# A change to a kernel

A Trainium2 kernel in raw Bass. Each change is traced through the code before it is run; then its result is given, and at the end why.

## The kernel

This version passes the check below. Parts that the changes do not touch are left out, as marked.

~~~python
import math
from contextlib import ExitStack
import concourse.bass as bass
from concourse import mybir
F32 = mybir.dt.float32
ALU = mybir.AluOpType
ACT = mybir.ActivationFunctionType
AX = mybir.AxisListType
P = 128
N = 1354
T = (N + P - 1) // P
NP = T * P
BANK = 512
CHUNKS = [(0, 512), (512, 512), (1024, N - 1024)]
PCHUNKS = [(0, 512), (512, 512), (1024, NP - 1024)]
GROUPS = [(0, 4), (4, 8), (8, T)]
# ... lines 17 to 19 left out
MASKED3 = -1e9
# ... lines 21 to 29 left out
        self.ps = ctx.enter_context(nc.psum_tensor("psum", [P, 8, BANK], F32))
        def sb(name, shape):
            return ctx.enter_context(nc.sbuf_tensor(name, shape, F32))
# ... lines 33 to 35 left out
        self.ident = sb("ident", [P, P])
# ... lines 37 to 40 left out
    def sems(self, *names):
        return [self.sem(n) for n in names]
# ... lines 43 to 46 left out
    def banks(self, first, count, columns):
        return self.ps[:, first:first + count, :].rearrange("p b c -> p (b c)")[:, 0:columns]
class Chain:
    def __init__(self, nc, engine, sem):
        self.nc, self.engine, self.sem, self.count = nc, engine, sem, 0
    def link(self, ins):
        self.mark(ins)
        self.engine.wait_ge(self.sem, self.count)
    def mark(self, ins):
        self.count += 1
        ins.then_inc(self.sem, 1)
# ... lines 58 to 78 left out
def turn_tiles(pe, core, src, turned, first_bank=0):
# ... lines 80 to 85 left out
def layernorm_stage(core, name, affine=None):
# ... lines 87 to 92 left out
        steps, var_ready, root_ready, n_ready, turned, nf_ready, loaded = core.sems(
            *[f"{name}_{s}" for s in ("steps", "var_ready", "root_ready", "n_ready", "turned", "nf_ready", "affine")])
# ... lines 95 to 109 left out
            def _(sp):
                if affine is not None:
                    for i in range(2):
                        sp.dma_start(gain[:, i:i + 1], affine[i]).then_inc(loaded, 16)
# ... lines 114 to 127 left out
            def _(pe):
                pe.wait_ge(n_ready, 1)
                turn_tiles(pe, core, core.n, turned)
# ... lines 131 to 137 left out
def router_stage(core, name, experts, wr, bias, b_out, comb, second_softmax, add_n, extra, feats, nodes):
    nc = core.nc
    cols = experts + extra
    with ExitStack() as ctx:
        def sb(n, shape):
            return ctx.enter_context(nc.sbuf_tensor(f"{name}_{n}", shape, F32))
# ... lines 144 to 148 left out
        m1, m2, d, e2, w1, w2, sm, rs = [sb(f"st{i}", [P, T]) for i in range(8)]
        loaded, logits, steps, exp_in, exp_out, comb_ready, turned, combt_ready, biased = core.sems(
            *[f"{name}_{s}" for s in ("loaded", "logits", "rsteps", "exp_in", "exp_out", "comb_ready",
                                      "comb_turned", "combt_ready", "bias_out")])
# ... lines 153 to 159 left out
            def _(sp):
                for dst, src in loads:
                    sp.dma_start(dst, src).then_inc(loaded, 16)
# ... lines 163 to 233 left out
def ffn_stage(core, name, experts, parts, func, w1, b1, w2, comb, feats):
# ... lines 235 to 237 left out
    with ExitStack() as ctx:
        def sb(n, shape):
            return ctx.enter_context(nc.sbuf_tensor(f"{name}_{n}", shape, F32))
# ... lines 241 to 260 left out
            def _(sp):
                for e in range(experts):
                    if e >= 2:
                        sp.wait_ge(y_made, 3 * (e - 1))
                    sp.dma_start(w1s[:, e % 2], w1[e].rearrange("p (c k) -> p c k", k=P)).then_inc(w_in[e % 2], 16)
                    sp.dma_start(w2s[:, e % 2], w2[e]).then_inc(w_in[e % 2], 16)
                    sp.dma_start(b1s[:, e % 2], b1[e]).then_inc(w_in[e % 2], 16)
# ... lines 268 to 321 left out
def deep_ffn_stage(core, name, experts, w1, b1, w2, b2, w3, comb, feats):
    nc = core.nc
    with ExitStack() as ctx:
        def sb(n, shape):
            return ctx.enter_context(nc.sbuf_tensor(f"{name}_{n}", shape, F32))
# ... lines 327 to 329 left out
        loaded, h1_made, h1_kept, h2_made, h2_kept, y_made, y_added = core.sems(
            *[f"{name}_{s}" for s in ("loaded", "h1_made", "h1_kept", "h2_made", "h2_kept", "y_made", "y_added")])
        loads = [(w1s, w1), (w2s, w2), (w3s, w3), (b1s, b1), (b2s, b2)]
        HB, YB = 0, 4
        order = [(1, 0)]
# ... lines 335 to 339 left out
            def _(sp):
                for dst, src in loads:
                    sp.dma_start(dst[:], src).then_inc(loaded, 16)
# ... lines 343 to 406 left out
def wait(engine, sem, value):
    if not isinstance(value, int) or value > 0:
        engine.wait_ge(sem, value)
class Items:
    def __init__(self, heads):
        self.heads, self.count = heads, heads * T
# ... lines 413 to 432 left out
class Mixing:
    TURN, OUT = 3, 6
    def __init__(self, core, ctx, name, items, values, width, out, out_width, source=None):
        nc = self.nc = core.nc
        self.core, self.items, self.values, self.width = core, items, values, width
        self.out, self.out_width = out, out_width
        if source is None:
            self.probs = ctx.enter_context(nc.sbuf_tensor(f"{name}_probs", [P, 2, NP], F32))
# ... lines 441 to 482 left out
    loaded, made, kept, node_made, node_kept = core.sems(
        *[f"{name}_{s}" for s in ("loaded", "made", "kept", "node_made", "node_kept")])
    with nc.Block() as block:
        @block.sync
        def _(sp):
            for dst, src in loads:
                sp.dma_start(dst, src).then_inc(loaded, 16)
# ... lines 490 to 528 left out
def graph_attention(core, name, heads, slope, adj, w_dram, bias_dram, a_src, a_dst, out, sums, unlinked, self_loops):
# ... lines 530 to 532 left out
    with ExitStack() as ctx:
        def sb(n, shape):
            return ctx.enter_context(nc.sbuf_tensor(f"{name}_{n}", shape, F32))
# ... lines 536 to 539 left out
        dst = sb("dst", [P, heads, N])
        src, src_sl = sb("src", [P, T * heads]), sb("src_sl", [P, T * heads])
        other = sb("other", [P, P])
        slots = 2 if heads == 1 else 1
        links = sb("links", [P, slots, NP])
        mask = sb("mask", [P, NP])
        masked, soft = sb("masked", [P, 2, N]), sb("soft", [P, 2, N])
        row_max = sb("row_max", [P, 2])
# ... lines 548 to 559 left out
        adj_in = core.sems(*[f"{name}_adj_in{i}" for i in range(slots)])
# ... lines 561 to 665 left out
def four_head_attention(core, h, out, sums):
    nc = core.nc
    name, heads, slope = "g1", 4, 0.2
# ... lines 669 to 674 left out
    with ExitStack() as ctx:
        def sb(n, shape, stack=ctx):
            return stack.enter_context(nc.sbuf_tensor(f"{name}_{n}", shape, F32))
# ... lines 678 to 681 left out
        src, dst_node, dst_slope = [sb(n, [P, T * heads]) for n in ("src", "dst_node", "dst_slope")]
        row_max, score_max = sb("row_max", [P, T * heads]), sb("score_max", [P, T * heads])
# ... lines 684 to 693 left out
        adj_in = [adj_in0, adj_in1]
        with ExitStack() as first:
            hf, tmp = sb("hf", [P, NP], first), sb("tmp", [P, T, P], first)
            tmp2 = sb("tmp2", [P, T, P], first)
            dst = sb("dst", [P, heads, N], first)
            links, mask = sb("links", [P, 2, NP], first), sb("mask", [P, 2, NP], first)
# ... lines 700 to 719 left out
                def _(pool):
                    for t in range(T):
                        pool.wait_ge(adj_in[t % 2], 16 * (t // 2 + 1))
                        wait(pool, maxed, heads * (t - 1))
                        nc.gpsimd.tensor_scalar(mask[:, t % 2, :], links[:, t % 2, :], 0.0, MASKED, ALU.is_le,
                                                ALU.mult).then_inc(mask_made, 1)
# ... lines 726 to 785 left out
        upper, lower = sb("upper", [P, slots, N]), sb("lower", [P, slots, N])
# ... lines 787 to 795 left out
        with nc.Block() as block:
# ... lines 797 to 833 left out
            def _(act):
# ... lines 835 to 852 left out
                for k, (hd, j) in enumerate(items):
# ... lines 854 to 857 left out
                    for i, (dest, bias) in enumerate(((upper, dst_node), (lower, dst_slope))):
                        at = j * heads + hd
                        nc.scalar.activation(dest[0:m, k % slots, :], shift_rep[0:m, hd % 2, i, :], ACT.Exp,
                                             bias=bias[0:m, at:at + 1]).then_inc(exp_made, 1)
# ... lines 862 to 904 left out
def gat_norm_stage(core, name, heads, out, sums, gain_dram, shift_dram):
    nc = core.nc
    with ExitStack() as ctx:
        def sb(n, shape):
            return ctx.enter_context(nc.sbuf_tensor(f"{name}_{n}", shape, F32))
        centred, square, stats = sb("centred", [P, T, P]), sb("square", [P, T, P]), sb("stats", [P, 6, T])
        gain, shift, inv = sb("gain", [P, P]), sb("shift", [P, P]), sb("inv", [P, T * heads])
        steps, loaded, var_ready, root_ready, n_ready = core.sems(
# ... lines 913 to 915 left out
            def _(sp):
                sp.dma_start(gain[:], gain_dram.partition_broadcast(P)).then_inc(loaded, 16)
                sp.dma_start(shift[:], shift_dram.partition_broadcast(P)).then_inc(loaded, 16)
            @block.scalar
            def _(act):
                act.wait_ge(var_ready, 1)
                nc.scalar.activation(stats[:, 3, :], stats[:, 2, :], ACT.Sqrt).then_inc(root_ready, 1)
# ... lines 923 to 936 left out
def gat_sigmoid_stage(core, name, out, sums):
    nc = core.nc
    with ExitStack() as ctx:
        inv = ctx.enter_context(nc.sbuf_tensor(f"{name}_inv", [P, T], F32))
        steps, ratio_ready, exp_ready = core.sems(*[f"{name}_{s}" for s in ("steps", "ratio_ready", "exp_ready")])
        with nc.Block() as block:
            @block.vector
            def _(dve):
                chain = Chain(nc, dve, steps)
                chain.link(nc.vector.reciprocal(inv[:], sums))
                nc.vector.tensor_tensor(out, out, per_node(inv[:]), ALU.mult).then_inc(ratio_ready, 1)
                dve.wait_ge(exp_ready, 1)
                chain.link(nc.vector.tensor_scalar(out, out, 1.0, None, ALU.add))
                chain.link(nc.vector.reciprocal(out, out))
                chain.link(nc.vector.tensor_tensor(core.x[:], core.x[:], out, ALU.add))
            @block.scalar
            def _(act):
                act.wait_ge(ratio_ready, 1)
                nc.scalar.activation(out, out, ACT.Exp, scale=-1.0).then_inc(exp_ready, 1)
def gat_layer(core, h, layer):
    nc = core.nc
    heads = 4 if layer == 1 else 1
    name = f"g{layer}"
    with ExitStack() as ctx:
# ... lines 961 to 965 left out
        else:
            s = h["g2_s"]
            graph_attention(core, name, heads, 0.01, h["adj"], h["g2_w"], h["g2_b"], s[0:P], s[P:2 * P], out, sums,
                            ALU.is_equal, True)
            gat_sigmoid_stage(core, "g2s", out[:], sums[:])
def masked_attention(core, h):
    nc = core.nc
    name, heads = "g3", 4
# ... lines 974 to 978 left out
    bf16 = mybir.dt.bfloat16
    items = [(hd, j) for hd in range(heads) for j in range(T)]
    def depth(j):
        return P if j < T - 1 else last
    def group(g):
        return slice(g * dh, (g + 1) * dh)
    def side_groups(hd):
        return (hd + 1) % heads, (hd + 2) % heads
    with ExitStack() as ctx:
        def sb(n, shape, stack=ctx, dtype=F32):
            return stack.enter_context(nc.sbuf_tensor(f"{name}_{n}", shape, dtype))
        w, wo = sb("w", [P, 3, P]), sb("wo", [dv, heads, P + 1])
        qk_bias, v_bias, o_bias, gb = sb("qk_bias", [P, 2]), sb("v_bias", [P, P]), sb("o_bias", [P, P]), sb("gb", [P, 1])
        values = sb("values", [P, T, heads, dv])
        q_main, k_main, q_side, k_side = [sb(n, [P, heads, NP], dtype=bf16)
                                          for n in ("q_main", "k_main", "q_side", "k_side")]
        row_max = sb("row_max", [P, T, heads])
# ... lines 996 to 1010 stand in the diff
                           (qk_bias[:, 0:1], b[0:P].unsqueeze(1)), (qk_bias[:, 1:2], b[P:2 * P].unsqueeze(1)),
                           (v_bias[:], b[2 * P:3 * P].partition_broadcast(P)),
                           (o_bias[:], h["g3_bo"].partition_broadcast(P)),
# ... lines 1014 to 1038 stand in the diff
                    nc.gpsimd.memset(k_side[:], 1.0).then_inc(cleared, 1)
                    nc.gpsimd.memset(max_parts[:], 0.0).then_inc(cleared, 1)
                @block.scalar
                def _(act):
                    nc.scalar.activation(q[:], q[:], ACT.Copy, scale=float(dh) ** -0.5).then_inc(split, 1)
                    act.wait_ge(split, 1)
                    nc.scalar.activation(parts[0][0][:], q[:], ACT.Copy).then_inc(parted, 1)
                    nc.scalar.activation(parts[1][0][:], kf[:], ACT.Copy).then_inc(parted, 1)
                    for i in range(2):
                        act.wait_ge(split, 2 + i)
                        nc.scalar.activation(parts[i][1][:], rest[i][:], ACT.Copy).then_inc(parted, 1)
                @block.vector
                def _(dve):
                    for i, src in enumerate((q, kf)):
                        dve.wait_ge(parted, 1 + i)
                        nc.vector.tensor_tensor(rest[i][:], src[:], parts[i][0][:], ALU.subtract).then_inc(split, 1)
                    nc.vector.memset(values[:, :, :, dh:dv], 1.0).then_inc(set_up, 1)
                    nc.vector.tensor_copy(values[:, :, :, 0:dh],
                                          v[:].rearrange("p t (h d) -> p t h d", h=heads)).then_inc(set_up, 1)
                    nc.vector.memset(wo[dh:dv, :, :], 0.0).then_inc(set_up, 1)
                    nc.vector.memset(wo[0:dh, :, P:P + 1], 0.0).then_inc(set_up, 1)
                    dve.wait_ge(set_up, 4)
                    nc.vector.memset(wo[dh:dv, :, P:P + 1], 1.0).then_inc(set_up, 1)
# ... lines 1062 to 1140 stand in the diff
        (max_turned, max_set, made, added, probs_ready, mixed, out_kept, ready, projected, taken,
         final) = core.sems(*[f"{name}_{s}" for s in (
             "max_turned", "max_set", "turned_scores", "added", "probs_ready", "mixed", "out_kept", "ready", "projected",
             "taken", "final")])
        with nc.Block() as block:
            @block.tensor
            def _(pe):
                for g, (a, e) in enumerate(GROUPS):
                    for t in range(a, e):
                        mm = nc.tensor.transpose(core.ps[:, out_bank + g, (t - a) * P:(t - a + 1) * P],
                                                 max_parts[:, t].rearrange("p h d -> p (h d)"), core.ident[:])
                    mm.then_inc(max_turned, 1)
                def score(k):
                    hd, j = items[k]
                    if j == 0:
                        pe.wait_ge(max_set, 3 * (hd + 1))
                    for c, (a, wd) in enumerate(CHUNKS):
                        u = 3 * k + c
                        wait(pe, added, u + 1 - score_banks)
                        for left, right in ((k_main, q_main), (k_side, q_side)):
                            mm = nc.tensor.matmul(core.ps[0:depth(j), u % score_banks, 0:wd],
                                                  left[:, hd, j * P:j * P + depth(j)], right[:, hd, a:a + wd],
                                                  start=(left is k_main), stop=(left is k_side))
# ... lines 1164 to 1198 left out
            def _(dve):
                nc.vector.memset(out_t[:, :, N:NP], 1.0).then_inc(ready, 1)
                for k, (hd, j) in enumerate(items):
                    m = depth(j)
                    wait(dve, mixed, k + 1 - slots)
                    for c, (a, wd) in enumerate(CHUNKS):
                        u = 3 * k + c
                        dve.wait_ge(made, u + 1)
                        nc.vector.tensor_tensor(scores[0:m, k % slots, a:a + wd],
                                                core.ps[0:m, u % score_banks, 0:wd], bias_t[0:m, j, a:a + wd],
                                                ALU.add).then_inc(added, 1)
        with nc.Block() as block:
            units = [(pair, t) for pair in range(heads // 2) for t in range(T)]
            @block.tensor
            def _(pe):
                for u, (pair, t) in enumerate(units):
                    wait(pe, taken, u - 7)
                    for i in range(2):
                        mm = nc.tensor.matmul(core.ps[:, u % 8, i * (P + 1):(i + 1) * (P + 1)],
                                              out_t[:, 2 * pair + i, t * P:(t + 1) * P], wo[:, 2 * pair + i, :],
                                              start=True, stop=True)
                    mm.then_inc(projected, 1)
            @block.vector
# ... lines 1222 to 1286 stand in the diff
                    nc.scalar.activation(probs[:, t, 0:N], s, ACT.Exp, bias=neg_max[:, t:t + 1],
# ... lines 1288 to 1296 stand in the diff
                                            negate=True).then_inc(maxed, 1)
def top_p_stage(core, name, halvings, rounds, probs, sums, adj_t, xf, spread, xa, mixed_xa):
    nc = core.nc
    all_rounds = -(-N // 8)
    last = N - (T - 1) * P
    items = Items(1)
    with ExitStack() as ctx:
        def sb(n, shape, dtype=F32):
            return ctx.enter_context(nc.sbuf_tensor(f"{name}_{n}", shape, dtype))
        low, middle, mass, room, flags = [sb(n, [P, T]) for n in ("low", "middle", "mass", "room", "flags")]
        below = sb("below", [P, T, NP])
        ratio = sb("ratio", [P, halvings])
        product = sb("product", [P, 2, N])
        largest, keep = sb("largest", [P, T, 8]), sb("keep", [P, T, 8])
        before = sb("before", [P, T, 9])
# ... lines 1312 to 1317 left out
        steps, set_up, a_in0, a_in1, mixed, spread_kept = core.sems(
            *[f"{name}_{s}" for s in ("steps", "set_up", "a_in0", "a_in1", "mixed", "spread_kept")])
        halved = core.sems(*[f"{name}_halved{i}" for i in range(len(PARTS))])
        general = core.sems(*[f"{name}_general{i}" for i in range(len(PARTS))])
        a_in = [a_in0, a_in1]
        with nc.Block() as block:
            @block.sync
            def _(sp):
                for t in range(T):
                    wait(sp, mixed, t - 1)
                    sp.dma_start(block_in[:, t % 2], adj_t[t]).then_inc(a_in[t % 2], 16)
# ... lines 1329 to 1356 left out
            def _(dve):
# ... lines 1358 to 1368 left out
                def select(a, b, halved, general):
# ... lines 1370 to 1373 left out
                        def link(ins, behind=0):
                            at[0] += 1
                            ins.then_inc(halved, 1)
                            dve.wait_ge(halved, i * per + at[0] - behind)
# ... lines 1378 to 1390 left out
                    for t in tiles:
                        ins = nc.vector.scalar_tensor_tensor(out=below[:, t, 0:N], in0=probs[:, t, 0:N],
# ... lines 1393 to 1425 left out
                    with dve.If(sum(still_open[1:], still_open[0]) > 0):
                        with dve.Fori(0, all_rounds - rounds) as i:
                            at = [0]
                            per_round = 2 * (b - a) + 2 + 2 * 11
                            def link(ins):
                                ins.then_inc(general, 1)
                                dve.wait_ge(general, i * per_round + at[0] + 1)
                                nc.vector.tensor_copy(pause[:, 1:2], pause[:, 0:1]).then_inc(general, 1)
                                at[0] += 2
                            def mark(ins):
                                ins.then_inc(general, 1)
                                at[0] += 1
# ... lines 1438 to 1444 left out
def update_stage(core, name, z, xa, xf, mixed_xa, spread, u1, u2, xaf):
    nc = core.nc
    with ExitStack() as ctx:
        def sb(n, shape):
            return ctx.enter_context(nc.sbuf_tensor(f"{name}_{n}", shape, F32))
        w1, w2, xff = sb("w1", [P, P]), sb("w2", [P, P]), sb("xff", [P, NP])
        inv = sb("inv", [P, T])
        loaded, steps, mixed_ready, turned, kept, z_made = core.sems(
# ... lines 1453 to 1455 left out
            def _(sp):
                sp.dma_start(w1[:], u1).then_inc(loaded, 16)
                sp.dma_start(w2[:], u2).then_inc(loaded, 16)
# ... lines 1459 to 1488 left out
            def _(act):
                for i, dst in enumerate((xaf, xff)):
                    for g, (a, w) in enumerate(PCHUNKS):
                        act.wait_ge(turned, 3 * i + g + 1)
                        nc.scalar.activation(dst[:, a:a + w], core.banks(3 * i + g, 1, w), ACT.Copy).then_inc(kept, 1)
def propagation_layer(core, h):
    nc = core.nc
    with ExitStack() as ctx:
        def sb(n, shape):
            return ctx.enter_context(nc.sbuf_tensor(f"g0_{n}", shape, F32))
        z = sb("z", [P, T, P])
        with ExitStack() as inner:
            def sbi(n, shape):
                return inner.enter_context(nc.sbuf_tensor(f"g0_{n}", shape, F32))
# ... lines 1503 to 1508 left out
                def _(dve):
                    nc.vector.memset(xa[:, :, P:P + 1], 1.0).then_inc(started, 1)
                    nc.vector.memset(xf[:, :, P:P + 1], 1.0).then_inc(started, 1)
                    nc.vector.memset(probs[:, :, N:NP], 0.0).then_inc(started, 1)
                    nc.vector.tensor_copy(z[:], core.n[:]).then_inc(started, 1)
                    nc.vector.tensor_copy(xa[:, :, 0:P], core.n[:]).then_inc(started, 1)
                    nc.vector.tensor_copy(xf[:, :, 0:P], core.n[:]).then_inc(started, 1)
# ... lines 1516 to 1522 left out
def load_stage(core, x, identity):
    nc = core.nc
    loaded, cleared = core.sems("x_loaded", "x_cleared")
    with nc.Block() as block:
        @block.vector
        def _(dve):
            nc.vector.memset(core.x[:, T - 1, :], 0.0).then_inc(cleared, 1)
        @block.sync
        def _(sp):
            full = (T - 1) * P
            sp.dma_start(core.x[:, 0:T - 1, :], x[0:full, :].rearrange("(t p) d -> p t d", p=P)).then_inc(loaded, 16)
            sp.dma_start(core.ident[:], identity).then_inc(loaded, 16)
            sp.wait_ge(cleared, 1)
            sp.dma_start(core.x[0:N - full, T - 1, :], x[full:N, :]).then_inc(loaded, 16)
            sp.wait_ge(loaded, 48)
# ... lines 1538 to 1542 left out
        def _(sp):
            full = (T - 1) * P
            sp.dma_start(out[0:full, :].rearrange("(t p) d -> p t d", p=P), core.x[:, 0:T - 1, :]).then_inc(stored, 16)
            sp.dma_start(out[full:N, :], core.x[0:N - full, T - 1, :]).then_inc(stored, 16)
            sp.wait_ge(stored, 32)
def program(nc, h, out, only=None):
    with ExitStack() as ctx:
        core = Core(nc, ctx)
# ... lines 1551 to 1590 left out
def kernel(**inputs):
# ... lines 1592 to 1595 left out
    adj = np.zeros((NP, NP), np.float32)
# ... lines 1597 to 1645 left out
~~~

## The check

Each version is built for the chip and then run in the instruction-level simulator with its race detector on. The run must end, and the outputs must be finite and agree with the reference within bounds. A version can fail by a data race, a semaphore race, a deadlock, NaN or inf, wrong values, a read of memory that it has not written, or a refusal by the build. The simulator fills memory that was never written with NaN and refuses most reads of bytes that still belong to an earlier tile.

## Change 1, to the kernel above

~~~diff
--- before.py
+++ after.py
@@ -996,15 +996,16 @@
         max_parts = sb("max_parts", [P, T, heads, dh])
         bias_t = sb("bias_t", [P, T, NP])
         b = h["g3_b"]
-        (wo_ready, split, parted, moved, cleared, set_up, adj_in0, adj_in1, edge_made, bias_made, bias_turned,
-         bias_kept, scored, maxed, steps, third_parts) = core.sems(*[f"{name}_{s}" for s in (
-             "wo_ready", "split", "parted", "moved", "cleared", "set_up", "adj_in0", "adj_in1", "edge_made",
-             "bias_made", "bias_turned", "bias_kept", "scored", "maxed", "steps", "third_parts")])
+        (copied, split, parted, moved, cleared, set_up, adj_in0, adj_in1, edge_made, bias_made, bias_turned,
+         bias_kept, scored, maxed, steps) = core.sems(*[f"{name}_{s}" for s in (
+             "copied", "split", "parted", "moved", "cleared", "set_up", "adj_in0", "adj_in1", "edge_made",
+             "bias_made", "bias_turned", "bias_kept", "scored", "maxed", "steps")])
         adj_in = [adj_in0, adj_in1]
+        second = ctx.enter_context(ExitStack())
+        parts = [[sb(f"part{i}{p}", [P, NP], second, bf16) for p in range(3)] for i in range(2)]
         with ExitStack() as first:
             q, kf, v = sb("q", [P, NP], first), sb("k", [P, NP], first), sb("v", [P, T, P], first)
             rest = [sb(f"rest{i}", [P, NP], first) for i in range(2)]
-            parts = [[sb(f"part{i}{p}", [P, NP], first, bf16) for p in range(3)] for i in range(2)]
             project_stage(core, name, core.nf,
                           [(w[:], h["g3_w"].rearrange("p (c k) -> p c k", k=P)),
                            (wo[0:dh, :, 0:P], h["g3_wo"].rearrange("(h d) c -> d h c", d=dh)),
@@ -1014,25 +1015,7 @@
                            (gb[:], h["g3_gb"].partition_broadcast(P))],
                           [(q, w[:, 0, :], 1.0, qk_bias[:, 0:1]), (kf, w[:, 1, :], 1.0, qk_bias[:, 1:2])],
                           [(v, w[:, 2, :], v_bias[:])])
-            moves = []
-            for hd in range(heads):
-                s1, s2 = side_groups(hd)
-                moves += [(1, q_main, hd, 0, 0, 0), (1, q_main, hd, 1, 0, 0), (2, k_main, hd, 0, 1, 0),
-                          (2, k_main, hd, 2, 1, 0), (3, q_main, hd, 2, 0, 1), (3, q_main, hd, 3, 0, 1),
-                          (4, k_main, hd, 1, 1, 1), (4, k_main, hd, 3, 1, 1), (1, q_side, hd, s1, 0, 0),
-                          (2, k_side, hd, s2, 1, 0), (5, q_side, hd, s2, 0, 2), (6, k_side, hd, s1, 1, 2)]
-            moves.sort(key=lambda m: (m[0], m[2]))
             with nc.Block() as block:
-                @block.sync
-                def _(sp):
-                    sp.wait_ge(cleared, 2)
-                    for ready, dest, hd, g, i, p in moves:
-                        if ready <= 4:
-                            sp.wait_ge(parted, ready)
-                        else:
-                            sp.wait_ge(third_parts, ready - 4)
-                        sp.dma_start(dest[group(g), hd, :], parts[i][p][group(hd), :]).then_inc(moved, 16)
-                    sp.wait_ge(moved, 16 * len(moves))
                 @block.gpsimd
                 def _(pool):
                     nc.gpsimd.memset(q_side[:], 0.0).then_inc(cleared, 1)
@@ -1062,79 +1045,94 @@
                     for i in range(2):
                         dve.wait_ge(parted, 3 + i)
                         nc.vector.tensor_tensor(parts[i][2][:], rest[i][:], parts[i][1][:],
-                                                ALU.subtract).then_inc(third_parts, 1)
-        with ExitStack() as second:
-            links, edge, bias = [sb(n, [P, 2, NP], second) for n in ("links", "edge", "bias")]
-            biased = sb("biased", [P, 2, N], second)
-            max_rest = sb("max_rest", [P, T, heads], second)
-            max_high = sb("max_high", [P, 2, T, heads], second, bf16)
-            with nc.Block() as block:
-                @block.sync
-                def _(sp):
-                    for t in range(T):
-                        wait(sp, bias_made, t - 1)
-                        sp.dma_start(links[:, t % 2, :], h["adj"][t * P:(t + 1) * P, :]).then_inc(adj_in[t % 2], 16)
-                @block.gpsimd
-                def _(pool):
-                    for t in range(T):
-                        pool.wait_ge(adj_in[t % 2], 16 * (t // 2 + 1))
-                        wait(pool, bias_made, t - 1)
-                        nc.gpsimd.tensor_scalar(edge[:, t % 2, :], links[:, t % 2, :], 0.0, MASKED3, ALU.is_equal,
-                                                ALU.mult).then_inc(edge_made, 1)
-                @block.tensor
-                def _(pe):
-                    for t in range(T):
-                        for hd in range(heads):
-                            k = t * heads + hd
-                            wait(pe, maxed, k - 1)
-                            for left, right in ((q_main, k_main), (q_side, k_side)):
-                                for c, (a, wd) in enumerate(CHUNKS):
-                                    mm = nc.tensor.matmul(core.ps[:, 3 * (k % 2) + c, 0:wd],
-                                                          left[:, hd, t * P:(t + 1) * P], right[:, hd, a:a + wd],
-                                                          start=(left is q_main), stop=(left is q_side))
-                            mm.then_inc(scored, 1)
-                        pe.wait_ge(bias_made, t + 1)
-                        for g, (a, e) in enumerate(GROUPS):
-                            u = 3 * t + g
-                            wait(pe, bias_kept, u - 1)
-                            for j in range(a, e):
-                                mm = nc.tensor.transpose(core.ps[:, 6 + u % 2, (j - a) * P:(j - a + 1) * P],
-                                                         bias[:, t % 2, j * P:(j + 1) * P], core.ident[:])
-                            mm.then_inc(bias_turned, 1)
-                @block.scalar
-                def _(act):
-                    for t in range(T):
-                        for g, (a, e) in enumerate(GROUPS):
-                            u = 3 * t + g
-                            act.wait_ge(bias_turned, u + 1)
-                            y = core.banks(6 + u % 2, 1, (e - a) * P).rearrange("p (t c) -> p t c", c=P)
-                            nc.scalar.activation(bias_t[:, a:e, t * P:(t + 1) * P], y, ACT.Copy).then_inc(bias_kept, 1)
-                @block.vector
-                def _(dve):
-                    for t in range(T):
-                        dve.wait_ge(edge_made, t + 1)
-                        wait(dve, bias_turned, 3 * (t - 1))
-                        wait(dve, maxed, heads * t)
-                        nc.vector.scalar_tensor_tensor(out=bias[:, t % 2, :], in0=links[:, t % 2, :],
-                                                       scalar=gb[:, 0:1], in1=edge[:, t % 2, :], op0=ALU.mult,
-                                                       op1=ALU.add).then_inc(bias_made, 1)
-                        dve.wait_ge(bias_made, t + 1)
-                        for hd in range(heads):
-                            k = t * heads + hd
-                            dve.wait_ge(scored, k + 1)
-                            wait(dve, maxed, k - 1)
-                            nc.vector.tensor_tensor_reduce(biased[:, k % 2, :], core.banks(3 * (k % 2), 3, N),
-                                                           bias[:, t % 2, 0:N], 1.0, -3e38, ALU.add, ALU.max,
-                                                           row_max[:, t, hd:hd + 1]).then_inc(maxed, 1)
-                    dve.wait_ge(maxed, heads * T)
-                    chain = Chain(nc, dve, steps)
-                    part = [max_parts[:, :, :, p] for p in range(3)]
-                    chain.link(nc.vector.tensor_scalar(max_rest[:], row_max[:], -1.0, None, ALU.mult))
-                    for p in range(2):
-                        chain.link(nc.vector.tensor_copy(max_high[:, p], max_rest[:]))
-                        chain.mark(nc.vector.tensor_copy(part[p], max_high[:, p]))
-                        chain.link(nc.vector.tensor_tensor(max_rest[:], max_rest[:], max_high[:, p], ALU.subtract))
-                    chain.link(nc.vector.tensor_copy(part[2], max_rest[:]))
+                                                ALU.subtract).then_inc(set_up, 1)
+        moves = []
+        for dest, i, order in ((q_main, 0, (0, 0, 1, 1)), (k_main, 1, (0, 1, 0, 1))):
+            moves += [(dest[group(g), hd, :], parts[i][p][group(hd), :])
+                      for hd in range(heads) for g, p in enumerate(order)]
+        for hd in range(heads):
+            s1, s2 = side_groups(hd)
+            moves += [(dest[group(g), hd, :], parts[i][p][group(hd), :])
+                      for dest, g, i, p in ((q_side, s1, 0, 0), (k_side, s1, 1, 2), (q_side, s2, 0, 2), (k_side, s2, 1, 0))]
+        by_dve, by_dma = moves[:26], moves[26:]
+        links, edge, bias = [sb(n, [P, 2, NP], second) for n in ("links", "edge", "bias")]
+        biased = sb("biased", [P, 2, N], second)
+        max_rest = sb("max_rest", [P, T, heads], second)
+        max_high = sb("max_high", [P, 2, T, heads], second, bf16)
+        with nc.Block() as block:
+            @block.sync
+            def _(sp):
+                for t in range(T):
+                    wait(sp, bias_made, t - 1)
+                    sp.dma_start(links[:, t % 2, :], h["adj"][t * P:(t + 1) * P, :]).then_inc(adj_in[t % 2], 16)
+            @block.gpsimd
+            def _(pool):
+                for t in range(T):
+                    pool.wait_ge(adj_in[t % 2], 16 * (t // 2 + 1))
+                    wait(pool, bias_made, t - 1)
+                    nc.gpsimd.tensor_scalar(edge[:, t % 2, :], links[:, t % 2, :], 0.0, MASKED3, ALU.is_equal,
+                                            ALU.mult).then_inc(edge_made, 1)
+            @block.tensor
+            def _(pe):
+                pe.wait_ge(moved, 16 * len(by_dma))
+                pe.wait_ge(copied, len(by_dve))
+                for t in range(T):
+                    for hd in range(heads):
+                        k = t * heads + hd
+                        wait(pe, maxed, k - 1)
+                        for left, right in ((q_main, k_main), (q_side, k_side)):
+                            for c, (a, wd) in enumerate(CHUNKS):
+                                mm = nc.tensor.matmul(core.ps[:, 3 * (k % 2) + c, 0:wd],
+                                                      left[:, hd, t * P:(t + 1) * P], right[:, hd, a:a + wd],
+                                                      start=(left is q_main), stop=(left is q_side))
+                        mm.then_inc(scored, 1)
+                    pe.wait_ge(bias_made, t + 1)
+                    for g, (a, e) in enumerate(GROUPS):
+                        u = 3 * t + g
+                        wait(pe, bias_kept, u - 1)
+                        for j in range(a, e):
+                            mm = nc.tensor.transpose(core.ps[:, 6 + u % 2, (j - a) * P:(j - a + 1) * P],
+                                                     bias[:, t % 2, j * P:(j + 1) * P], core.ident[:])
+                        mm.then_inc(bias_turned, 1)
+            @block.scalar
+            def _(act):
+                for dest, src in by_dma:
+                    act.dma_start(dest, src).then_inc(moved, 16)
+                for t in range(T):
+                    for g, (a, e) in enumerate(GROUPS):
+                        u = 3 * t + g
+                        act.wait_ge(bias_turned, u + 1)
+                        y = core.banks(6 + u % 2, 1, (e - a) * P).rearrange("p (t c) -> p t c", c=P)
+                        nc.scalar.activation(bias_t[:, a:e, t * P:(t + 1) * P], y, ACT.Copy).then_inc(bias_kept, 1)
+            @block.vector
+            def _(dve):
+                for dest, src in by_dve:
+                    nc.vector.tensor_copy(dest, src).then_inc(copied, 1)
+                for t in range(T):
+                    dve.wait_ge(edge_made, t + 1)
+                    wait(dve, bias_turned, 3 * (t - 1))
+                    wait(dve, maxed, heads * t)
+                    nc.vector.scalar_tensor_tensor(out=bias[:, t % 2, :], in0=links[:, t % 2, :],
+                                                   scalar=gb[:, 0:1], in1=edge[:, t % 2, :], op0=ALU.mult,
+                                                   op1=ALU.add).then_inc(bias_made, 1)
+                    dve.wait_ge(bias_made, t + 1)
+                    for hd in range(heads):
+                        k = t * heads + hd
+                        dve.wait_ge(scored, k + 1)
+                        wait(dve, maxed, k - 1)
+                        nc.vector.tensor_tensor_reduce(biased[:, k % 2, :], core.banks(3 * (k % 2), 3, N),
+                                                       bias[:, t % 2, 0:N], 1.0, -3e38, ALU.add, ALU.max,
+                                                       row_max[:, t, hd:hd + 1]).then_inc(maxed, 1)
+                dve.wait_ge(maxed, heads * T)
+                chain = Chain(nc, dve, steps)
+                part = [max_parts[:, :, :, p] for p in range(3)]
+                chain.link(nc.vector.tensor_scalar(max_rest[:], row_max[:], -1.0, None, ALU.mult))
+                for p in range(2):
+                    chain.link(nc.vector.tensor_copy(max_high[:, p], max_rest[:]))
+                    chain.mark(nc.vector.tensor_copy(part[p], max_high[:, p]))
+                    chain.link(nc.vector.tensor_tensor(max_rest[:], max_rest[:], max_high[:, p], ALU.subtract))
+                chain.link(nc.vector.tensor_copy(part[2], max_rest[:]))
+        second.close()
         scores = sb("scores", [P, slots, N])
         out_t = sb("out_t", [dv, heads, NP])
         inv = sb("inv", [P, 2, T, 2])
@@ -1222,65 +1220,86 @@
             def _(dve):
                 chain = Chain(nc, dve, final)
                 chain.link(nc.vector.tensor_tensor(core.x[:], core.x[:], over_tiles(o_bias[:]), ALU.add))
+                def add(u, i):
+                    pair, t = units[u]
+                    dve.wait_ge(final, chain.count - (i == 1 and u + 1 < len(units)))
+                    ins = nc.vector.scalar_tensor_tensor(out=core.x[:, t, :],
+                                                         in0=core.ps[:, u % 8, i * (P + 1):i * (P + 1) + P],
+                                                         scalar=inv[:, pair, t, i:i + 1], in1=core.x[:, t, :],
+                                                         op0=ALU.mult, op1=ALU.add)
+                    if i == 0:
+                        chain.mark(ins)
+                    else:
+                        ins.then_inc(taken, 1)
                 for u, (pair, t) in enumerate(units):
                     dve.wait_ge(projected, u + 1)
+                    if pair:
+                        dve.wait_ge(taken, u - T + 1)
                     y = core.ps[:, u % 8, 0:2 * (P + 1)].rearrange("p (i c) -> p i c", c=P + 1)
-                    chain.link(nc.vector.reciprocal(inv[:, pair, t, :], y[:, :, P]))
-                    for i in range(2):
-                        ins = nc.vector.scalar_tensor_tensor(out=core.x[:, t, :], in0=y[:, i, 0:P],
-                                                             scalar=inv[:, pair, t, i:i + 1], in1=core.x[:, t, :],
-                                                             op0=ALU.mult, op1=ALU.add)
-                        if i == 0:
-                            chain.link(ins)
-                        else:
-                            ins.then_inc(taken, 1)
-                            dve.wait_ge(taken, u + 1)
+                    chain.mark(nc.vector.reciprocal(inv[:, pair, t, :], y[:, :, P]))
+                    if u >= 1:
+                        add(u - 1, 1)
+                    add(u, 0)
+                add(len(units) - 1, 1)
 def scores_stage(core, name, feats, w, probs, sums):
     nc = core.nc
     da = w["w1"].shape[1]
+    bf16 = mybir.dt.bfloat16
+    lower, upper = slice(0, da), slice(da, 2 * da)
     with ExitStack() as ctx:
-        def sb(n, shape):
-            return ctx.enter_context(nc.sbuf_tensor(f"{name}_{n}", shape, F32))
-        w1, w2, w3 = sb("w1", [P, da]), sb("w2", [da, da]), sb("w3", [P, da])
-        low, q, kf = sb("low", [da, NP]), sb("q", [da, NP]), sb("k", [da, NP])
+        def sb(n, shape, dtype=F32):
+            return ctx.enter_context(nc.sbuf_tensor(f"{name}_{n}", shape, dtype))
+        w1, w2, w3 = sb("w1", [P, da]), sb("w2", [da, 2, da]), sb("w3", [P, 2, da])
+        low = sb("low", [da, NP])
+        rest_q, rest_k = sb("rest_q", [P, NP]), sb("rest_k", [P, NP])
+        q1, q2, q13, k12, k2, k31 = [sb(n, [P, NP], bf16) for n in ("q1", "q2", "q13", "k12", "k2", "k31")]
         neg_max = sb("neg_max", [P, T])
-        loaded, low_made, q_made, k_made, low_kept, q_kept, k_kept, scored, maxed, shifted, done = core.sems(
-            *[f"{name}_{s}" for s in ("loaded", "low_made", "q_made", "k_made", "low_kept", "q_kept", "k_kept",
-                                      "scored", "maxed", "shifted", "done")])
+        loaded, low_made, q_made, k_made, low_kept, q_parts, k_parts, rests, stacked, scored, maxed, done = core.sems(
+            *[f"{name}_{s}" for s in ("loaded", "low_made", "q_made", "k_made", "low_kept", "q_parts", "k_parts",
+                                      "rests", "stacked", "scored", "maxed", "done")])
         with nc.Block() as block:
             @block.sync
             def _(sp):
-                for dst, src in ((w1, w["w1"]), (w2, w["w2"]), (w3, w["w3"])):
-                    sp.dma_start(dst[:], src).then_inc(loaded, 16)
+                sp.dma_start(w1[:], w["w1"]).then_inc(loaded, 16)
+                for i in range(2):
+                    sp.dma_start(w2[:, i, :], w["w2"]).then_inc(loaded, 16)
+                    sp.dma_start(w3[:, i, :], w["w3"]).then_inc(loaded, 16)
             @block.tensor
             def _(pe):
-                pe.wait_ge(loaded, 48)
+                pe.wait_ge(loaded, 80)
                 for j, (a, c) in enumerate(PCHUNKS):
                     nc.tensor.matmul(core.ps[0:da, j, 0:c], w1[:], feats[:, a:a + c], start=True,
                                      stop=True).then_inc(low_made, 1)
                 for j, (a, c) in enumerate(PCHUNKS):
-                    nc.tensor.matmul(core.ps[0:da, 3 + j, 0:c], w3[:], feats[:, a:a + c], start=True,
-                                     stop=True).then_inc(k_made, 1)
+                    mm = nc.tensor.matmul(core.ps[:, 3 + j, 0:c], w3[:].rearrange("p i d -> p (i d)"),
+                                          feats[:, a:a + c], start=True, stop=True)
+                mm.then_inc(k_made, 1)
                 for j, (a, c) in enumerate(PCHUNKS):
                     pe.wait_ge(low_kept, j + 1)
-                    nc.tensor.matmul(core.ps[0:da, j, 0:c], w2[:], low[:, a:a + c], start=True,
-                                     stop=True).then_inc(q_made, 1)
-                pe.wait_ge(q_kept, 3)
-                pe.wait_ge(k_kept, 3)
+                    mm = nc.tensor.matmul(core.ps[:, j, 0:c], w2[:].rearrange("p i d -> p (i d)"),
+                                          low[:, a:a + c], start=True, stop=True)
+                mm.then_inc(q_made, 1)
+                pe.wait_ge(stacked, 5)
                 for t in range(T):
                     wait(pe, done, t - 1)
-                    for j, (a, c) in enumerate(CHUNKS):
-                        mm = nc.tensor.matmul(core.ps[:, 3 * (t % 2) + j, 0:c], q[:, t * P:(t + 1) * P],
-                                              kf[:, a:a + c], start=True, stop=True)
+                    for left, right in ((q1, k12), (q2, k12), (q13, k31)):
+                        for j, (a, c) in enumerate(CHUNKS):
+                            mm = nc.tensor.matmul(core.ps[:, 3 * (t % 2) + j, 0:c], left[:, t * P:(t + 1) * P],
+                                                  right[:, a:a + c], start=(left is q1), stop=(left is q13))
                     mm.then_inc(scored, 1)
             @block.scalar
             def _(act):
                 for j, (a, c) in enumerate(PCHUNKS):
                     act.wait_ge(low_made, j + 1)
                     nc.scalar.activation(low[:, a:a + c], core.ps[0:da, j, 0:c], ACT.Copy).then_inc(low_kept, 1)
-                for j, (a, c) in enumerate(PCHUNKS):
-                    act.wait_ge(q_made, j + 1)
-                    nc.scalar.activation(q[:, a:a + c], core.ps[0:da, j, 0:c], ACT.Copy).then_inc(q_kept, 1)
+                act.wait_ge(k_made, 1)
+                nc.scalar.activation(k12[:], core.banks(3, 3, NP), ACT.Copy).then_inc(k_parts, 1)
+                act.wait_ge(q_made, 1)
+                nc.scalar.activation(q1[:], core.banks(0, 3, NP), ACT.Copy).then_inc(q_parts, 1)
+                act.wait_ge(rests, 1)
+                nc.scalar.activation(k2[:], rest_k[:], ACT.Copy).then_inc(k_parts, 1)
+                act.wait_ge(rests, 2)
+                nc.scalar.activation(q2[:], rest_q[:], ACT.Copy).then_inc(q_parts, 1)
                 for t in range(T):
                     act.wait_ge(maxed, t + 1)
                     s = core.banks(3 * (t % 2), 3, N)
@@ -1288,9 +1307,21 @@
                                          accum_out=sums[:, t:t + 1]).then_inc(done, 1)
             @block.vector
             def _(dve):
-                for j, (a, c) in enumerate(PCHUNKS):
-                    dve.wait_ge(k_made, j + 1)
-                    nc.vector.tensor_copy(kf[:, a:a + c], core.ps[0:da, 3 + j, 0:c]).then_inc(k_kept, 1)
+                dve.wait_ge(k_parts, 1)
+                nc.vector.tensor_tensor(rest_k[:], core.banks(3, 3, NP), k12[:], ALU.subtract).then_inc(rests, 1)
+                nc.vector.tensor_copy(k31[upper, :], k12[upper, :]).then_inc(stacked, 1)
+                dve.wait_ge(q_parts, 1)
+                nc.vector.tensor_tensor(rest_q[:], core.banks(0, 3, NP), q1[:], ALU.subtract).then_inc(rests, 1)
+                nc.vector.tensor_copy(q13[lower, :], q1[lower, :]).then_inc(stacked, 1)
+                dve.wait_ge(k_parts, 2)
+                nc.vector.tensor_tensor(k31[lower, :], rest_k[lower, :], k2[lower, :],
+                                        ALU.subtract).then_inc(stacked, 1)
+                dve.wait_ge(rests, 1)
+                dve.wait_ge(stacked, 1)
+                nc.vector.tensor_copy(k12[upper, :], k2[upper, :]).then_inc(stacked, 1)
+                dve.wait_ge(q_parts, 2)
+                nc.vector.tensor_tensor(q13[upper, :], rest_q[upper, :], q2[upper, :],
+                                        ALU.subtract).then_inc(stacked, 1)
                 for t in range(T):
                     dve.wait_ge(scored, t + 1)
                     nc.vector.tensor_reduce(neg_max[:, t:t + 1], core.banks(3 * (t % 2), 3, N), AX.X, ALU.max,
~~~

### Trace

1. The diff in order.
 - Semaphores in `masked_attention`: `wo_ready` and `third_parts` go, `copied` arrives.
 - `parts` (six bf16 `[P, NP]`) moves from `first` to a new stack `second`.
 - The sync engine's DMA moves leave the first block, with waits on `cleared`, `parted` and `third_parts` and the final wait on `moved`. The third parts now increment `set_up`.
 - 48 moves are rebuilt: 26 VectorE copies and 22 ScalarE-queue DMAs in the next block. PE waits on `moved` and `copied`. `second.close()` precedes `scores`.
 - The final accumulation into `core.x` is pipelined with `final` and `taken`.
 - `scores_stage` uses bf16 splits `q1, q2, q13, k12, k2, k31`, doubled weights, banks 0 to 5, and new semaphores.

2. Semaphore names. `third_parts` was used only in removed lines among those printed. Lines 1164 to 1198 are left out, so a use of `wo_ready` there cannot be judged. `set_up`: four increments, `dve.wait_ge(set_up, 4)`, the fifth, then the two subtracts give 6 and 7. Both are issued after the wait on the same queue, so they cannot meet it.

3. Does the new move list equal the old one? Old `q_main` groups 0 to 3 take parts 0,0,1,1, and the new order is `(0, 0, 1, 1)`. Old `k_main` groups 0,1,2,3 take 0,1,0,1, as does the new order. Old sides: `q_side` s1 part 0, s2 part 2; `k_side` s2 part 0, s1 part 2. The new tuples give the same. 16 + 16 + 16 = 48, so `by_dma` has 22 entries and none is lost.

4. Who completes the sources? The third parts and both memsets run in the preceding block, and the moves in the next, with no semaphore. Everything rests on the end of a Block fencing engine instructions. The printed `wo` memset and `values` copy are likewise produced in one block, and the old `scores_stage` lets its last `done` increment go unwaited while `probs` is consumed in later blocks. What a Block does not fence is a DMA on the sync queue like the old moves, hence the old `sp.wait_ge(moved, ...)`. The new DMAs increment `moved` to 22 × 16 = 352 and PE waits for exactly `16 * len(by_dma)` = 352 in their own block. Full count means landed, as "DMA: Bandwidth & Descriptors" in the Trainium skill states.

5. Copies across partitions. `dest[group(g), hd, :]` and `parts[i][p][group(hd), :]` start at 0, 32, 64 or 96 with 32 rows when dh = 32 (four groups make P). The copy has one SBUF input, so the two-input quadrant hang has no candidate. Dest rows of DVE and DMA differ: move 25 is `k_main` hd 2 group 1, and move 26 starts at group 2. PE waits `copied >= 26`, so its first matmul sees all tiles.

6. Could the new waits lock? PE waits on ACT DMAs and DVE copies. ACT issues its 22 DMAs before waiting on `bias_turned`, and DVE copies before waiting on `edge_made`. Nothing in front of either group needs PE. For t=0 DVE writes `bias`, reaches `bias_made` 1, then waits for `scored` 1, which PE delivers. At t=10 the counts are as before. No cycle.

7. Lifetime and space. `first` closes above `parts` before `links` is allocated on `second`, so closing stays nested. `second.close()` follows the block in which PE has seen all moves. Visible bytes per partition at the second peak: q/k main and side 45056, `bias_t` 61952, `max_parts` 5632, `values` about 5.8 K, weights and small tiles about 5 K; `parts` 16896, links/edge/bias 33792, `biased` 10832, others 352. That is about 185 K; core's `x`, `n`, `nf` and `ident` add about 17.4 K, near 203 thousand against about 208 KiB (about 212,800). About 10 thousand remain, though some core lines are left out.

8. Final accumulation, by hand. The first link gives `final` 1.
 - u=0: reciprocal makes 2; `add(0,0)` waits 2, makes 3.
 - u=1: reciprocal makes 4; `add(0,1)` waits 4−1 = 3, so `add(0,0)` is complete, then raises `taken` to 1; `add(1,0)` waits 4, makes 5.
 - u=2: reciprocal makes 6, and `add(1,1)` waits 5.
 - Last: `add(21,1)` has u+1 = 22, subtracts nothing, and waits for `add(21,0)`.
 Can the reciprocal's increment satisfy a wait meant for the add in front of it? The Trainium skill's "PSUM — Partial Sum Buffer" calls the VectorE queue strict FIFO, and both increments come from that queue in order; the printed passing `maxed` wait at k−1 is of that kind.

9. `core.x[:, t]` across pairs: u=11 waits `taken >= 1`, which is `add(0,1)`; u=21 waits 11, `add(10,1)`. `inv` has a distinct slot per pair and t. PE at u=8 waits `taken >= 1`; that add waited for `add(0,0)`, which waited for reciprocal 0, so all readers of bank 0 are finished. `add(0,1)` needs only `projected` 2, so no deadlock.

10. `scores_stage` loads: 16 + 2 × 32 = 80, equal to the wait. Output `core.ps[:, ...]` has 128 rows, which requires 2·da = 128; da comes from left-out inputs. `w2` is `[da, 2, da]`, giving lhsT `[da, 128]` against `low` `[da, c]`, legal.

11. Banks. K goes to 3 to 5, `k_made` on the last in-order matmul. ACT reads 3 to 5 and raises `k_parts` to 1; only then DVE reads them, while ACT reads 0 to 2. Q writes bank j only after `low_kept >= j+1`. DVE reads 0 to 2 after `q_parts` 1. No simultaneous pair shares a bank.

12. Is `k12[upper]` overwritten too early? Its readers are `rest_k` (`rests` 1) and `k31[upper]` (`stacked` 1), and both are waited, beside `k_parts` 2 for the source. Before `stacked` reaches 5, DVE waited `q_parts` 2, whose ACT copy waited `rests` 2, so PE cannot overwrite banks 0 to 2 while `rest_q` reads. Each half of `q13` and `k31` is written before `stacked` 5. ACT waits `rests` 1 only after issuing k12 and q1, so no cycle.

13. Algebra: q1·k12 = q1k1+q1k2; q2·k12 = q2k1+q2k2; q13·k31 = q1k3+q3k1. Dropped terms are about 2^-24 relative. `start` falls on q1 and `stop` on q13 per bank, three separate banks. Two-input SBUF subtracts start both inputs at 0 or both at da.

14. Space in `scores_stage` grows about 17 K, with `below` (61952 bytes) not yet allocated, so it stays under the later stage's demand.

15. Weighing: no step left a fault. The riskiest new access is the overwrite of `k12[upper]`, closed by `dve.wait_ge(rests, 1)` and `dve.wait_ge(stacked, 1)`. Remaining doubt lies in unseen core allocations and in da. The forecast is a pass.

Verdict before the run: it passes the check (chance of passing: 84 in 100).

### Result

The version passed the check.

## Why change 1 passed

A near version failed with a data race:

~~~text
RaceCondition: Single-core race (core 0)
READ(g3_inv) without proper synchronization with prior op WRITE(g3_inv) which is DVE instruction #1560, but this READ is only synchronized with DVE instructions through #1559.
Prior Instruction I-9390 : DVE Reciprocal wait:S[g3_projected]>=1 out=[dt.float32@g3_inv_set:[[44, 128], [1, 2]]] in=[dt.float32@psum_set+128:[[4096, 128], [129, 2]]]  update:S[g3_final]++1
[cut]
~~~

From that version to this one (the hunks that bear on the fault; 8 others are left out):

~~~diff
--- before.py
+++ after.py
@@ -1219,5 +1223,5 @@
                 def add(u, i):
                     pair, t = units[u]
-                    dve.wait_ge(final, chain.count - 1 if u + 1 < len(units) or i == 0 else chain.count)
+                    dve.wait_ge(final, chain.count - (i == 1 and u + 1 < len(units)))
                     ins = nc.vector.scalar_tensor_tensor(out=core.x[:, t, :],
                                                          in0=core.ps[:, u % 8, i * (P + 1):i * (P + 1) + P],
~~~

The easiest place to break is the pipelined accumulation into `core.x`. `add(u, 0)` now follows `chain.mark(nc.vector.reciprocal(...))`, which does not wait, and reads `inv` as its scalar. The guard is `dve.wait_ge(final, chain.count - (i == 1 and u + 1 < len(units)))`. For i = 0 nothing is subtracted: after the first link and reciprocal 0 the count is 2, and the add waits for 2. Only a non-last i = 1 add subtracts one; for `add(0, 1)` that is 4 − 1 = 3, which covers `add(0, 0)` while reciprocal 1 may still run.

The near version subtracted one whenever `u + 1 < len(units) or i == 0`. `add(0, 0)` then waited for 1, the `o_bias` link alone. The message fits: the prior op is the Reciprocal with `wait:S[g3_projected]>=1`, instruction #1560, while the READ of `g3_inv` is synchronized only through #1559. The reading instruction is cut off; it is likely `add(0, 0)`.

The rule comes from the message, and the Trainium skill's VectorE page agrees: program order does not make a same-engine read-after-write safe, and a `[P,1]` scalar operand can be read stale. The old code had `chain.link` on the reciprocal.

The eight other hunks between the near version and this one are not printed, so what they change cannot be read here; the race reported on `inv` is explained by the printed line alone.

On a chip. No chip run of this version is shown, and a pass in the simulator leaves that open.

The trace in hindsight. The forecast was right. Step 8 decided it: its values 2, 3, 4, 3, 4, 5 recount correctly, and it has `add(0,0)` waiting for 2, exactly what the near version lacked. Step 15 ranked the `k12[upper]` overwrite as riskiest; that one is closed too, but the near run failed at `inv`. Step 4 rested on inference about Block fencing, step 7 on unprinted core allocations, step 10 on an unprinted `da`, and step 2 left `wo_ready` open. The pass settles, for the checker, the space, `da`, the name and the ordering across Blocks.

To carry over. When a linked VectorE chain is pipelined by waiting for "count minus one", compute for each call which instruction holds the last count. Subtract only where that instruction produces nothing the call reads, a `[P, 1]` scalar operand included, and neither reads nor writes anything the call overwrites.
